# A change to a kernel

A Trainium2 kernel in Tile for eight cores. Each change is traced through the code before it is run; then its result is given, and at the end why.

## The inputs

From the reference program:

~~~python
kernel_name = 'mk_recurrent_d1_jaxref_r8_742706'
~~~

The reference program's inputs, by name, type and shape, before any split over the cores:

~~~text
L0_attn_hidden_states: bfloat16 [4, 512, 256]
L0_attn_in_proj_w: bfloat16 [1344, 256]
L0_attn_conv_w: bfloat16 [768, 4]
L0_attn_conv_b: bfloat16 [768]
L0_attn_dt_bias: bfloat16 [64]
L0_attn_A_log: bfloat16 [64]
L0_attn_D: bfloat16 [64]
L0_attn_norm_w: bfloat16 [512]
L0_attn_out_proj_w: bfloat16 [256, 512]
L0_ffn_w_gate_up: bfloat16 [2048, 256]
L0_ffn_w_proj: bfloat16 [256, 1024]
~~~

## The kernel

This version passes the check below.

~~~python
import numpy as np
import ml_dtypes
import concourse.bass as bass
from concourse import mybir
from concourse.libnrt import CoreAddress
from concourse.replica_groups import get_dma_mask_from_physical, logical_to_physical_core_id
BF = mybir.dt.bfloat16
F32 = mybir.dt.float32
ACT = mybir.ActivationFunctionType
OP = mybir.AluOpType
AX = mybir.AxisListType
G8 = [list(range(8))]
A8 = ("core_a", "core_b", "hbm")
def input_shard_spec():
    return {
        "L0_attn_hidden_states": (("core_a", "core_b"), None, None),
        "L0_ffn_w_gate_up": (A8, None),
        "L0_ffn_w_proj": (None, A8),
    }
LV = (64, 32, 16, 8, 4, 2)
def _route(arm, rank):
    base = arm.logical - arm.logical % 8
    src = logical_to_physical_core_id(arm.logical, arm.pa.node_id)
    dst = logical_to_physical_core_id(base + rank, arm.pa.node_id)
    a = CoreAddress.from_physical(dst)
    return {"pid": a.pnc, "routing_id": a.rid, "dma_engine_mask": get_dma_mask_from_physical(src, dst)}
def _decay_masks():
    k = np.arange(128)[:, None]
    s = np.arange(128)[None, :]
    c = [k > s]
    for m in LV[1:]:
        c.append((k > s) & (s % (2 * m) < m) & (k < 2 * m * (s // (2 * m)) + m))
    c.append((k == s + 1) & (s % 2 == 0))
    r = []
    for m in LV:
        t = np.arange(128)
        t = t[t % (2 * m) >= m][None, :]
        r.append((k >= 2 * m * (t // (2 * m)) + m) & (k <= t))
    r.append(k <= s)
    return np.concatenate(c + r, 1).astype(ml_dtypes.bfloat16)
def _pair_masks():
    s = np.arange(128)[:, None]
    t = np.arange(128)[None, :]
    c = [(s == t)]
    for m in LV[1:] + (1,):
        c.append((s // (2 * m) == t // (2 * m)) & (s % (2 * m) < m) & (t % (2 * m) >= m))
    return np.concatenate(c, 1).astype(ml_dtypes.bfloat16)
def kernel(tc, ins, outs):
    nc = tc.nc
    x_d = ins["L0_attn_hidden_states"]
    win_d = ins["L0_attn_in_proj_w"]
    cw_d = ins["L0_attn_conv_w"]
    cb_d = ins["L0_attn_conv_b"]
    out = outs[0]
    dm_d = nc.inline_tensor(_decay_masks(), name="dm_tab")
    pm_np = _pair_masks()
    pm_d = nc.inline_tensor(np.ascontiguousarray(pm_np[:, 128:]), name="pm_tab")
    id_np = np.concatenate([pm_np[:, :128], np.zeros((128, 1)), np.ones((128, 1))], 1).astype(ml_dtypes.bfloat16)
    id_d = nc.inline_tensor(id_np, name="id_tab")
    with tc.sbuf_pool(name="sb", bufs=1) as sb, tc.psum_pool(name="ps", bufs=4) as pp:
        def T(shape, dt, name):
            return sb.tile(shape, dt, name=name)
        def PS(shape=(128, 512), dt=F32, tag="pt"):
            return pp.tile(list(shape), dt, name=tag, tag=tag)
        wall = T([128, 8, 512], BF, "wall")
        wpj = T([128, 8, 256], BF, "wpj")
        Sx = T([128, 512], BF, "Sx")
        oall = [T([128, 8, 256], BF, f"oall{b}") for b in range(2)]
        with tc.manual_schedule():
            def load_w(eng, dst, g, q):
                eng.dma_start(
                    out=dst[64 * q:64 * q + 64, :, :],
                    in_=win_d[512 * g:512 * g + 512, :].rearrange("(h k q) d -> q h k d", k=4, q=2)[q],
                )
            xt = T([128, 4, 256], BF, "xt")
            nc.sync.dma_start(out=xt[:], in_=x_d[0].rearrange("(b p) d -> p b d", p=128))
            nc.scalar.preload_act_table_set("natural_log_exp_and_others")
            cwx = T([128, 4, 4], BF, "cwx")
            cwB = T([128, 2, 4], BF, "cwB")
            idt = T([128, 130], BF, "idt")
            nc.scalar.dma_start(out=idt[:], in_=id_d[:, :])
            winB = T([64, 5, 256], BF, "winB")
            winX = T([128, 4, 256], BF, "winX")
            winG = T([128, 4, 256], BF, "winG")
            nc.sync.dma_start(out=winB[:], in_=win_d[1024:1344, :].rearrange("(k p) d -> p k d", p=64))
            load_w(nc.sync, winX, 1, 0)
            load_w(nc.gpsimd, winX, 1, 1)
            for q in range(2):
                nc.gpsimd.dma_start(out=cwx[64 * q:64 * q + 64], in_=cw_d[0:512, :].rearrange("(h k q) i -> q h k i", k=4, q=2)[q])
            nc.gpsimd.dma_start(out=cwB[:], in_=cw_d[512:768, :].rearrange("(k p) i -> p k i", p=128))
            cbr = T([1, 768], BF, "cbr")
            nc.scalar.dma_start(out=cbr[:], in_=cb_d[:].unsqueeze(0))
            alog = T([128, 64], BF, "alog")
            nc.scalar.dma_start(out=alog[:], in_=ins["L0_attn_A_log"][:].unsqueeze(0).broadcast_to([128, 64]))
            dtb = T([1, 64], BF, "dtb")
            nc.scalar.dma_start(out=dtb[:], in_=ins["L0_attn_dt_bias"][:].unsqueeze(0))
            fw = T([128, 12, 64], BF, "fw")
            nc.sync.dma_start(out=fw[:, 0:8, :], in_=ins["L0_ffn_w_gate_up"].rearrange("(r p) (g e) -> p r g e", p=128, e=64))
            nc.sync.dma_start(out=fw[:, 8:12, :], in_=ins["L0_ffn_w_proj"].rearrange("(r p) (g e) -> p r g e", p=128, e=64))
            dm = T([128, 1408], BF, "dm")
            nc.sync.dma_start(out=dm[:], in_=dm_d[:, :])
            wout = T([128, 2, 512], BF, "wout")
            nc.sync.dma_start(out=wout[:], in_=ins["L0_attn_out_proj_w"].rearrange("(r p) c -> p r c", p=128))
            load_w(nc.sync, winG, 0, 0)
            load_w(nc.sync, winG, 0, 1)
            pm = T([128, 768], BF, "pm")
            nc.sync.dma_start(out=pm[:], in_=pm_d[:, :])
            cbB = T([128, 2], BF, "cbB")
            dsk = T([128, 64], BF, "dsk")
            nc.sync.dma_start(out=cbB[:], in_=cb_d[512:768].rearrange("(k p) -> p k", p=128))
            nc.sync.dma_start(out=dsk[:], in_=ins["L0_attn_D"][:].unsqueeze(0).broadcast_to([128, 64]))
            nw = T([128, 4], BF, "nw")
            for q in range(2):
                nc.sync.dma_start(out=nw[64 * q:64 * q + 64, :], in_=ins["L0_attn_norm_w"].rearrange("(h k q) -> q h k", k=4, q=2)[q])
            with tc.collective(replica_groups=G8, shared_outs=[wall[:], wpj[:], Sx[:], oall[0][:], oall[1][:]], sems=9) as cc:
                _body(nc, tc, sb, T, PS, cc, locals())
def _body(nc, tc, sb, T, PS, cc, L):
    (xt, idt, winB, winX, winG, cwx, cwB, cbB, dtb, alog, cbr, dm, fw, dsk, pm, wout, nw, wall, wpj, Sx, oall, out) = (
        L[n] for n in "xt idt winB winX winG cwx cwB cbB dtb alog cbr dm fw dsk pm wout nw wall wpj Sx oall out".split())
    sem_w, sem_p, sem_s, *sem_o = cc.sems
    V, P, A = nc.vector, nc.gpsimd, nc.scalar
    ident = idt[:, 0:128]
    def bc(ap, n):
        return ap.unsqueeze(1).broadcast_to([128, n, 64])
    def ph(ap):
        return ap.rearrange("s b (p h) -> s b p h", h=64)
    def ph1(ap):
        return ap.rearrange("s (p h) -> s p h", h=64)
    def wb(w2):
        return w2.unsqueeze(2).broadcast_to([128, 2, 8, 64])
    ep = T([128, 4], F32, "ep")
    V.memset(ep[:, 0:1], 1e-5)
    V.memset(ep[:, 1:2], float(np.finfo(np.float32).eps))
    mh = T([128, 2], F32, "mh")
    V.memset(mh[:], -0.5)
    ones = T([128, 256], BF, "ones")
    V.memset(ones[:], 1.0)
    def warm(n, tag="pt"):
        pwm = PS(tag=tag)
        for _ in range(n):
            nc.tensor.matmul(pwm[:, 0:256], lhsT=ones[:, 0:128], rhs=ones[:], start=True, stop=True)
    warm(15)
    pid_v = V.partition_id()
    half_v = pid_v % 2
    own = [nc.s_assert_within(half_v * 2 + b, 0, 3) for b in range(2)]
    def xown(b):
        return xt[:, bass.ds(own[b], 1), :].rearrange("p a d -> p (a d)") if b < 2 else xt[:, 1, :]
    st = T([128, 3, 6], F32, "st")
    mv = [T([128, n, 2], F32, f"mv{n}") for n in (2, 1)]
    rs = [T([128, n], F32, f"rs{n}") for n in (2, 1)]
    def rstd(i):
        rl = T([128, 2 - i], F32, f"rl{i}")
        A.activation(out=rl[:], in_=mv[i][:, :, 1], func=ACT.Ln, bias=ep[:, 0:1])
        A.activation(out=rs[i][:], in_=rl[:], func=ACT.Exp, scale=-0.5)
    for b in range(2):
        V.bn_stats(out=st[:, b, :], in_=xown(b))
    for b in range(2):
        V.bn_aggr(out=mv[0][:, b, :], in_=st[:, b, :])
    rstd(0)
    V.bn_stats(out=st[:, 2, :], in_=xown(2))
    V.bn_aggr(out=mv[1][:, 0, :], in_=st[:, 2, :])
    rstd(1)
    cwf = T([128, 6, 4], F32, "cwf")
    dgB = T([128, 2, 4, 128], BF, "dgB")
    dgX = [T([128, 4, 128], BF, f"dgX{k}") for k in range(4)]
    def diag(eng, k, i):
        o = dgB[:, k - 4, i, :] if k >= 4 else dgX[k][:, i, :]
        eng.tensor_scalar(out=o, in0=ident, scalar1=cwf[:, k, i:i + 1], scalar2=None, op0=OP.mult)
    flag = T([128, 1], F32, "flag")
    V.tensor_copy(flag[:], idt[:, bass.ds(128 + half_v, 1)])
    P.tensor_copy(cwf[:, 0:4], cwx[:])
    cbf = T([128, 2], F32, "cbf")
    xn = T([128, 3, 256], BF, "xn")
    rsh = T([128, 1], F32, "rsh")
    def normalize(b):
        V.tensor_scalar(out=xn[:, b, :], in0=xown(b), scalar1=mv[b // 2][:, b % 2, 0:1], scalar2=rsh[:] if b == 2 else rs[0][:, b:b + 1], op0=OP.subtract, op1=OP.mult)
    for b in range(2):
        normalize(b)
    V.tensor_tensor(out=rsh[:], in0=rs[1][:], in1=flag[:], op=OP.mult)
    V.tensor_copy(cwf[:, 4:6], cwB[:])
    normalize(2)
    for i in range(3):
        diag(V, 5, i)
    for i in range(4):
        diag(P, 3, i)
    for k in (2, 1):
        for i in range(4):
            diag(P, k, i)
    P.tensor_copy(cbf[:], cbB[:])
    diag(P, 0, 3)
    nwf = T([128, 4], F32, "nwf")
    P.tensor_copy(nwf[:], nw[:])
    absum = T([128, 12], F32, "absum")
    scb = T([128, 12], BF, "scb")
    rsc = T([128, 12], F32, "rsc")
    qr = T([128, 12, 64], BF, "qr")
    qw = T([128, 12, 64], BF, "qw")
    winT = T([128, 2, 512], BF, "winT")
    wgT = T([128, 2, 512], BF, "wgT")
    winBT = T([128, 2, 320], BF, "winBT")
    xnT = T([128, 2, 260], BF, "xnT")
    def copy(eng, out, in_):
        if eng is A:
            A.copy(out=out, in_=in_)
        else:
            eng.tensor_copy(out, in_)
    def w_tr(src, m, n, tag="pt", between=()):
        pt = PS((128, 2, 512), BF, tag)
        for k in range(n):
            if k < len(between):
                between[k]()
            for kd in range(2):
                nc.tensor.transpose(pt[:, kd, m * k:m * k + m], src[:, k, kd * 128:kd * 128 + 128], ident[0:m, 0:m])
        return pt
    ptB = w_tr(winB, 64, 5)
    A.copy(out=winBT[:], in_=ptB[:, :, 0:320])
    for i in range(4):
        A.activation(out=dgB[:, 0, i, :], in_=ident, func=ACT.Copy, scale=cwf[:, 4, i:i + 1])
    pt = PS((128, 2, 512), BF)
    def xn_tr(b):
        for kd in range(2):
            nc.tensor.transpose(pt[:, kd, b * 128:b * 128 + 128], xn[:, b, kd * 128:kd * 128 + 128], ident)
    def halo_tr():
        for kd in range(2):
            nc.tensor.transpose(pt[:, kd, 256:288], xn[96:128, 2, kd * 128:kd * 128 + 128], ident[96:128, 96:128])
    ptX = w_tr(winX, 128, 4, between=(lambda: xn_tr(0), lambda: xn_tr(1), halo_tr))
    pz = PS((128, 2, 64), tag="py")
    nc.tensor.matmul(pz[:], lhsT=ones[0:1, 0:128], rhs=dtb[0:1, :].unsqueeze(1).broadcast_to([1, 2, 64]), start=True, stop=False)
    pcx = [PS(tag="py") for b in range(2)]
    def bias(b):
        nc.tensor.matmul(pcx[b][:], lhsT=ones[0:1, 0:128], rhs=cbr[0:1, 0:512].rearrange("o (h p) -> o p h", p=8), start=True, stop=False)
    bias(0)
    V.tensor_copy(xnT[:, :, 4:260], pt[:, :, 0:256])
    V.tensor_copy(xnT[:, :, 1:4], pt[:, :, 285:288])
    V.tensor_copy(winT[:], ptX[:])
    for b in range(2):
        for kd in range(2):
            nc.tensor.matmul(pz[:, b, :], lhsT=xnT[:, kd, 4 + 128 * b:132 + 128 * b], rhs=winBT[:, kd, 256:320], start=False, stop=b == 1 and kd == 1)
    az = T([128, 2, 64], F32, "az")
    A.activation(out=az[:], in_=pz[:], func=ACT.Abs)
    eA = T([128, 64], F32, "eA")
    A.activation(out=eA[:], in_=alog[:], func=ACT.Exp)
    ez = T([128, 2, 64], F32, "ez")
    A.activation(out=ez[:], in_=az[:], func=ACT.Exp, scale=-1.0)
    lz = T([128, 2, 64], F32, "lz")
    A.activation(out=lz[:], in_=ez[:], func=ACT.Ln, bias=1.0)
    xbB = T([128, 2, 260], BF, "xbB")
    xbX = T([128, 4, 260], BF, "xbX")
    pxk = {}
    def proj(k):
        px = pxk[k] = PS()
        for kd in range(2):
            lhsT = winBT[:, kd, 128 * (k - 4):128 * (k - 3)] if k >= 4 else winT[:, kd, 128 * k:128 * k + 128]
            nc.tensor.matmul(px[:, 0:259], lhsT=lhsT, rhs=xnT[:, kd, 1:260], start=kd == 0, stop=kd == 1)
    def proj_out(k, eng):
        copy(eng, xbB[:, k - 4, 1:260] if k >= 4 else xbX[:, k, 1:260], pxk[k][:, 0:259])
    proj(5)
    proj(4)
    for k in range(4):
        if k == 3:
            bias(1)
        proj(k)
    proj_out(5, V)
    proj_out(4, V)
    for k in range(4):
        proj_out(k, A)
    dtf = T([128, 2, 64], F32, "dtf")
    dt = T([128, 2, 64], BF, "dt")
    dA = T([128, 2, 2, 64], BF, "dA")
    V.scalar_tensor_tensor(out=dtf[:], in0=pz[:], scalar=0.0, in1=lz[:], op0=OP.max, op1=OP.add)
    for q in range(2):
        V.scalar_tensor_tensor(out=dA[:, :, q, :], in0=dtf[:], scalar=-1.0, in1=bc(eA[:], 2), op0=OP.mult, op1=OP.mult)
    P.tensor_copy(dt[:], dtf[:])
    dA2 = dA[:, :, 0, :]
    wE = T([128, 2, 2, 64], BF, "wE")
    wL = T([128, 7, 2, 64], BF, "wL")
    sfx = dm[:, 0:128]
    pw = PS((128, 4, 128))
    nc.tensor.matmul(pw[:, 0, 0:64], lhsT=sfx, rhs=dA[:, 0, 0, :], start=True, stop=False)
    nc.tensor.matmul(pw[:, 0, 0:64], lhsT=ones[:, 0:128], rhs=dA[:, 1, 0, :], start=False, stop=True)
    nc.tensor.matmul(pw[:, 0, 64:128], lhsT=sfx, rhs=dA[:, 1, 0, :], start=True, stop=True)
    nc.tensor.matmul(pw[:, 1, 0:64], lhsT=sfx, rhs=dA[:, 0, 0, :], start=True, stop=True)
    nc.tensor.matmul(pw[:, 1, 64:128], lhsT=ones[:, 0:128], rhs=dA[:, 0, 0, :], start=True, stop=True)
    nc.tensor.matmul(pw[:, 2, :], lhsT=dm[0:64, 0:128], rhs=dA[0:64, :, 0, :], start=True, stop=True)
    nc.tensor.matmul(pw[:, 3, :], lhsT=dm[:, 128:256], rhs=dA2, start=True, stop=True)
    pw2 = PS((128, 4, 128))
    for j in range(4):
        nc.tensor.matmul(pw2[:, j, :], lhsT=dm[:, 128 * (j + 2):128 * (j + 3)], rhs=dA2, start=True, stop=True)
    pw3 = PS((128, 4, 128))
    nc.tensor.matmul(pw3[:, 0, :], lhsT=dm[:, 768:896], rhs=dA2, start=True, stop=True)
    pwt = []
    for b in range(2):
        p_ = PS(tag=("pt", "py")[b])
        nc.tensor.matmul(p_[:], lhsT=dA[:, b].rearrange("k q h -> k (q h)"), rhs=dm[:, 896:1408], start=True, stop=True)
        pwt.append(p_)
    A.activation(out=wE[:], in_=pw[:, 0:2, :].rearrange("p i (b h) -> p i b h", b=2), func=ACT.Exp)
    A.activation(out=wL[:, 0:2], in_=pw[:, 2:4, :].rearrange("p i (b h) -> p i b h", b=2), func=ACT.Exp)
    A.activation(out=wL[:, 2:6], in_=pw2[:].rearrange("p i (b h) -> p i b h", b=2), func=ACT.Exp)
    A.activation(out=wL[:, 6], in_=pw3[:, 0, :].rearrange("p (b h) -> p b h", b=2), func=ACT.Exp)
    wT = []
    for b in range(2):
        w_ = T([128, 512], BF, f"wT{b}")
        A.activation(out=w_[:], in_=pwt[b][:], func=ACT.Exp)
        wT.append(w_)
    A.preload_act_table_set("silu_and_others")
    MAGIC = 12582912.0
    V.tensor_reduce(out=absum[:], in_=fw[:], axis=AX.X, op=OP.add, apply_absolute_value=True)
    diag(V, 5, 3)
    V.tensor_scalar(out=scb[:], in0=absum[:], scalar1=1.0 / 64, scalar2=1e-8, op0=OP.mult, op1=OP.max)
    diag(V, 0, 0)
    V.reciprocal(out=rsc[:], in_=scb[:])
    diag(V, 0, 1)
    V.tensor_tensor(out=qr[:], in0=fw[:], in1=rsc[:].unsqueeze(2).broadcast_to([128, 12, 64]), op=OP.mult)
    diag(V, 0, 2)
    V.tensor_scalar(out=qr[:], in0=qr[:], scalar1=-1.0, scalar2=1.0, op0=OP.max, op1=OP.min)
    V.tensor_scalar(out=qr[:], in0=qr[:], scalar1=MAGIC, scalar2=-MAGIC, op0=OP.add, op1=OP.add)
    for gs in (slice(0, 8), slice(8, 12)):
        V.tensor_tensor(out=qw[:, gs], in0=qr[:, gs], in1=scb[:, gs].unsqueeze(2).broadcast_to([128, gs.stop - gs.start, 64]), op=OP.mult)
    BC = T([128, 2, 256], BF, "BC")
    pbc = PS((128, 2, 256), tag="py")
    BT, CT = BC[:, 0, :], BC[:, 1, :]
    for j in (1, 0):
        for i in range(4):
            nc.tensor.matmul(pbc[:, j, :], lhsT=dgB[:, j, i, :], rhs=xbB[:, j, 1 + i:257 + i], start=i == 0, stop=i == 3)
    xs = T([128, 2, 512], BF, "xs")
    ptq = PS((128, 8, 128), BF)
    qs = T([128, 768], BF, "qs")
    qf = qw[:].rearrange("p g e -> p (g e)")
    def tr_q(part):
        for i in (range(4), range(4, 6))[part]:
            kd, r = (i // 2, i % 2) if part == 0 else (0, 0)
            c = r * 256 + kd * 128 if part == 0 else 512 + (i - 4) * 128
            nc.tensor.transpose(ptq[:, i, :], qf[:, c:c + 128], ident)
    for b in range(2):
        for k in (3, 2, 1, 0):
            for i in range(4):
                nc.tensor.matmul(pcx[b][:, 128 * k:128 * k + 128], lhsT=xbX[:, k, 1 + i + 128 * b:129 + i + 128 * b], rhs=dgX[k][:, i, :], start=False, stop=k == 0 and i == 3)
    tr_q(0)
    A.activation(out=xs[:, 0, :], in_=pcx[0][:], func=ACT.Silu)
    A.activation(out=BC[:, 1, :], in_=pbc[:, 1, :], func=ACT.Silu, bias=cbf[:, 1:2])
    A.activation(out=xs[:, 1, :], in_=pcx[1][:], func=ACT.Silu)
    A.activation(out=BC[:, 0, :], in_=pbc[:, 0, :], func=ACT.Silu, bias=cbf[:, 0:1])
    xdt = T([128, 2, 512], BF, "xdt")
    XE = T([128, 2, 512], BF, "XE")
    def state_in(b):
        V.tensor_tensor(out=ph1(XE[:, b, :]), in0=ph1(xdt[:, b, :]), in1=bc(wE[:, 0, b, :], 8), op=OP.mult)
    def x_dt(b):
        V.tensor_tensor(out=ph1(xdt[:, b, :]), in0=ph1(xs[:, b, :]), in1=bc(dt[:, b, :], 8), op=OP.mult)
    x_dt(0)
    V.tensor_copy(qs[:, 0:512], ptq[:, 0:4, :].rearrange("p a b -> p (a b)"))
    i_w = cc.remote_dma_broadcast_einops(wall[:], qs[:, 0:512], remote_sem=sem_w, repeat="R p f -> S p R f")
    state_in(0)
    x_dt(1)
    state_in(1)
    Xe = T([128, 512], BF, "Xe")
    P.tensor_tensor(out=ph1(Xe[:]), in0=ph1(xdt[:, 0, :]), in1=bc(wE[:, 1, 0], 8), op=OP.mult)
    woT = T([128, 4, 256], BF, "woT")
    pwo = PS((128, 4, 256), BF, "py")
    def tr_wo(r):
        for k in range(4):
            for q in range(2):
                nc.tensor.transpose(pwo[64 * q:64 * q + 64, k, r * 128:r * 128 + 128], wout[:, r, :].rearrange("m (h k q) -> m k q h", k=4, q=2)[:, k, q], ident)
    ptG = w_tr(winG, 128, 4)
    tr_q(1)
    tr_wo(0)
    pg = PS((128, 4, 128))
    nc.tensor.matmul(pg[:, 0:2, :], lhsT=BT[:, 0:128], rhs=CT, start=True, stop=True)
    nc.tensor.matmul(pg[:, 2, :], lhsT=BT[:, 128:256], rhs=CT[:, 128:256], start=True, stop=True)
    pb = PS((128, 2, 128), BF)
    for c in range(2):
        nc.tensor.transpose(pb[:, c, :], BT[:, 128 * c:128 * c + 128], ident)
    tr_wo(1)
    bc_ = T([128, 256], BF, "bc_")
    P.tensor_tensor(out=bc_[:], in0=BT, in1=CT, op=OP.mult)
    gd = T([128, 2], F32, "gd")
    Bt = T([128, 2, 128], BF, "Bt")
    Gs = T([128, 3, 128], BF, "Gs")
    Dx = T([128, 2, 512], BF, "Dx")
    A.copy(out=wgT[:], in_=ptG[:])
    A.copy(out=Gs[:], in_=pg[:, 0:3, :])
    A.copy(out=Bt[:], in_=pb[:])
    A.copy(out=qs[:, 512:768], in_=ptq[:, 4:6, :].rearrange("p a b -> p (a b)"))
    sg = T([128, 4, 256], BF, "sg")
    pgts = []
    for k2 in range(2):
        pgt = PS((128, 2, 256), tag="py")
        for k in range(2):
            for kd in range(2):
                nc.tensor.matmul(pgt[:, k, :], lhsT=wgT[:, kd, 256 * k2 + 128 * k:256 * k2 + 128 * k + 128], rhs=xnT[:, kd, 4:260], start=kd == 0, stop=kd == 1)
        pgts.append(pgt)
    def gate(k2):
        A.activation(out=sg[:, 2 * k2:2 * k2 + 2, :], in_=pgts[k2][:], func=ACT.Silu)
    gate(0)
    gate(1)
    psS = PS()
    for b in range(2):
        nc.tensor.matmul(psS[:], lhsT=Bt[:, b, :], rhs=XE[:, b, :], start=b == 0, stop=b == 1)
    Ss = T([128, 512], BF, "Ss")
    A.copy(out=Ss[:], in_=psS[:])
    for b in range(2):
        nc.tensor.matmul(pg[:, 3, b:b + 1], lhsT=bc_[:, 128 * b:128 * b + 128], rhs=ones[:, 0:1], start=True, stop=True)
    A.copy(out=gd[:], in_=pg[:, 3, 0:2])
    GM = [T([128, 6, 128], BF, f"GM{b}") for b in range(2)]
    wd = T([128, 2, 64], F32, "wd")
    wD = T([128, 2, 64], BF, "wD")
    junk = T([128, 4, 128], BF, "junk")
    def gmask(eng, b):
        eng.tensor_tensor(out=GM[b][:], in0=Gs[:, 2 * b, :].unsqueeze(1).broadcast_to([128, 6, 128]), in1=pm[:].rearrange("s (m t) -> s m t", t=128), op=OP.mult)
    X = [T([128, 2, 512], BF, f"X{j}") for j in range(7)]
    def build(j, eng):
        eng.tensor_tensor(out=ph(X[j][:]), in0=ph(xdt[:]), in1=wb(wL[:, j]), op=OP.mult)
    gmask(P, 1)
    build(6, P)
    for arm in tc.SwitchCoreId(engines=[mybir.EngineType.Pool], n=128):
        peer = _route(arm, (arm.logical % 8) ^ 1)
        assert peer["dma_engine_mask"].bit_count() == 16
        cc.remote_dma(Sx[:], Ss[:], remote_sem=sem_s, **peer)
    build(0, V)
    gmask(V, 0)
    build(1, V)
    build(2, V)
    build(3, V)
    build(4, V)
    def tsel(ap, m):
        return ap.rearrange("p k (n j) -> p k n j", j=2 * m)[:, :, :, m:2 * m]
    tt = {}
    def level_pair(j2, b):
        pj = PS((128, 2, 4, 64))
        for i in range(2):
            j = 2 * j2 + i
            m = LV[j]
            for k in range(4):
                if j == 0:
                    nc.tensor.matmul(pj[:, i, k, :], lhsT=X[0][0:64, b, 128 * k:128 * k + 128], rhs=Gs[0:64, 2 * b, 64:128], start=True, stop=True)
                else:
                    rhs = GM[b][:, j - 1, :].rearrange("s (n j) -> s n j", j=2 * m)[:, :, m:2 * m]
                    nc.tensor.matmul(pj[:, i, k, :].rearrange("c (n j) -> c n j", j=m), lhsT=X[j][:, b, 128 * k:128 * k + 128], rhs=rhs, start=True, stop=True)
        ev = sb.tile([128, 2, 4, 64], BF, name="ev", bufs=4)
        A.copy(out=ev[:], in_=pj[:])
        return ev
    def scale_pair(j2, b, ev):
        t_ = T([128, 2, 4, 64], BF, f"tt{j2}{b}")
        V.tensor_tensor(out=t_[:], in0=ev[:], in1=wT[b][:, 128 * j2:128 * j2 + 128].rearrange("c (i t) -> c i t", i=2).unsqueeze(2).broadcast_to([128, 2, 4, 64]), op=OP.mult)
        tt[j2, b] = t_
    hT = T([128, 8, 256], BF, "hT")
    hsq = T([128, 8, 256], BF, "hsq")
    def ffn(b, mm, mid=None):
        tk = slice(128 * b, 128 * b + 128)
        pgu = PS((128, 4, 128), tag="py" if (b, mm) in ((0, 0), (0, 1)) else "pt")
        for i, src in enumerate((mm, 4 + mm)):
            for j in range(2):
                for kd in range(2):
                    nc.tensor.matmul(pgu[:, 2 * i + j, :], lhsT=wall[:, src, kd * 256 + j * 128:kd * 256 + j * 128 + 128], rhs=xnT[:, kd, 4 + 128 * b:132 + 128 * b], start=kd == 0, stop=kd == 1)
        u = sb.tile([128, 2, 128], BF, name="u", bufs=3)
        A.activation(out=u[:], in_=pgu[:, 0:2, :], func=ACT.Silu)
        if mid:
            mid()
        h_ = hT[:, 2 * mm:2 * mm + 2, tk]
        V.tensor_tensor(out=h_, in0=u[:], in1=pgu[:, 2:4, :], op=OP.mult)
    def square(b, mm, eng=None):
        h_ = hT[:, 2 * mm:2 * mm + 2, 128 * b:128 * b + 128]
        if eng is A:
            A.activation(out=hsq[:, 2 * mm:2 * mm + 2, 128 * b:128 * b + 128], in_=h_, func=ACT.Square)
            return
        P.tensor_tensor(out=hsq[:, 2 * mm:2 * mm + 2, 128 * b:128 * b + 128], in0=h_, in1=h_, op=OP.mult)
    pys = {}
    def y_first(b):
        py = pys[b] = PS((128, 4, 128), tag="py")
        for k in range(4):
            ck = slice(128 * k, 128 * k + 128)
            nc.tensor.matmul(py[:, k, :], lhsT=Dx[:, b, ck], rhs=ident, start=k == 0, stop=False)
            nc.tensor.matmul(py[:, k, :].rearrange("c (n j) -> c n j", j=2)[:, :, 1], lhsT=X[6][:, b, ck], rhs=GM[b][:, 5, :].rearrange("s (n j) -> s n j", j=2)[:, :, 1], start=False, stop=False)
    def y_add(j2, b, js=None):
        for j in js or (2 * j2, 2 * j2 + 1):
            nc.tensor.matmul(tsel(pys[b][:], LV[j]), lhsT=ident, rhs=tt[j2, b][:, j % 2].rearrange("c k (n j) -> c k n j", j=LV[j]), start=False, stop=False)
    for b in range(2):
        P.tensor_scalar(out=wd[:, b, :], in0=dtf[:, b, :], scalar1=gd[:, b:b + 1], scalar2=None, op0=OP.mult)
        P.tensor_tensor(out=wD[:, b, :], in0=wd[:, b, :], in1=dsk[:], op=OP.add)
        P.tensor_tensor(out=ph1(Dx[:, b, :]), in0=ph1(xs[:, b, :]), in1=bc(wD[:, b, :], 8), op=OP.mult)
    ev00 = level_pair(0, 0)
    ev01 = level_pair(0, 1)
    scale_pair(0, 0, ev00)
    cc.wait_inc(sem_w, i_w, acquire=[wall[:]])
    ffn(0, 0)
    build(5, V)
    ffn(0, 1)
    scale_pair(0, 1, ev01)
    ev10 = level_pair(1, 0)
    ev11 = level_pair(1, 1)
    scale_pair(1, 0, ev10)
    scale_pair(1, 1, ev11)
    i_p = cc.remote_dma_broadcast_einops(wpj[:], qs[:, 512:768], remote_sem=sem_p, repeat="R p f -> S p R f")
    ffn(0, 2)
    for mm in range(2):
        square(0, mm)
    ev20 = level_pair(2, 0)
    scale_pair(2, 0, ev20)
    cc.wait_inc(sem_s, 16, acquire=[Sx[:]])
    cc.wait_inc(sem_p, i_p, acquire=[wpj[:]])
    Sp = T([128, 2, 512], BF, "Sp")
    A.activation(out=Sp[:, 0, :], in_=Sx[:], func=ACT.Copy, scale=flag[:, 0:1])
    V.tensor_tensor(out=ph1(Sp[:, 1, :]), in0=ph1(Sp[:, 0, :]), in1=bc(wE[:, 1, 1], 8), op=OP.mult)
    ffn(0, 3)
    ev21 = level_pair(2, 1)
    y_first(0)
    for j2 in range(3):
        y_add(j2, 0)
    t0, hgs, pos, t1s = [], [], [], []
    vv = T([128, 4], F32, "vv")
    iv = T([128, 4], F32, "iv")
    gg = T([128, 2, 256], F32, "gg")
    def add_level(j, b, eng=V):
        o = tsel(t0[b][:], LV[j])
        eng.tensor_tensor(out=o, in0=o, in1=tt[j // 2, b][:, j % 2].rearrange("c k (n j) -> c k n j", j=LV[j]), op=OP.add)
    def prev_y(b):
        p0 = PS((128, 4, 128))
        for k in range(4):
            if b == 1:
                nc.tensor.matmul(p0[:, k, :], lhsT=Xe[:, 128 * k:128 * k + 128], rhs=Gs[:, 1, :], start=k == 0, stop=False)
        for k in range(4):
            nc.tensor.matmul(p0[:, k, :], lhsT=Sp[:, b, 128 * k:128 * k + 128], rhs=CT[:, 128 * b:128 * b + 128], start=b == 0, stop=b == 0 or k == 3)
        return p0
    def prev_scale(b, p0, eng=V):
        t_ = T([128, 4, 128], BF, f"t0{b}")
        eng.tensor_tensor(out=t_[:], in0=p0[:], in1=wT[b][:, 384:512].unsqueeze(1).broadcast_to([128, 4, 128]), op=OP.mult)
        t0.append(t_)
    def y_out(b):
        nc.tensor.matmul(pys[b][:], lhsT=ident, rhs=t0[b][:], start=False, stop=True)
    def hg_out(b):
        hg = T([128, 4, 128], BF, f"hg{b}")
        V.tensor_tensor(out=hg[:], in0=pys[b][:], in1=sg[:, :, 128 * b:128 * b + 128], op=OP.mult)
        hgs.append(hg)
    pf = [PS((128, 2, 256), tag="py") for b in range(2)]
    def down(b, ms):
        for m in ms:
            nc.tensor.matmul(pf[b][:, 0, :], lhsT=hT[:, m, 128 * b:128 * b + 128], rhs=wpj[:, m, :], start=m == 0, stop=m == 7)
    def power(i):
        P.tensor_tensor(out=iv[:, i:i + 1], in0=vv[:, i:i + 1], in1=mh[:, 0:1], op=OP.pow)
    def ffn_norm(b):
        pq = PS((128, 2, 256))
        for m in range(8):
            nc.tensor.matmul(pq[:, 0, 0:1], lhsT=hsq[:, m, 128 * b:128 * b + 128], rhs=ones[:, 0:1], start=m == 0, stop=m == 7)
        return pq
    def ffn_power(b, pq):
        V.tensor_scalar(out=vv[:, b:b + 1], in0=pq[:, 0, 0:1], scalar1=1.0 / 1024, scalar2=float(np.finfo(np.float32).eps), op0=OP.mult, op1=OP.add)
        power(b)
    def y_norm(b):
        pgr = PS((128, 4, 128))
        for k in range(4):
            nc.tensor.matmul(pgr[:, 0, :], lhsT=hgs[b][:, k, :], rhs=hgs[b][:, k, :], start=k == 0, stop=k == 3)
        V.tensor_tensor_reduce(out=junk[:, 2 + b, :], in0=pgr[:, 0, :], in1=ident, scale=1.0 / 512, scalar=1e-5, op0=OP.mult, op1=OP.add, accum_out=vv[:, 2 + b:3 + b])
        power(2 + b)
    def y_norm_sq(b):
        hq = T([128, 4, 128], BF, f"hq{b}")
        A.activation(out=hq[:], in_=hgs[b][:], func=ACT.Square)
        pgr = PS((128, 4, 128))
        for k in range(4):
            nc.tensor.matmul(pgr[:, 0, 0:1], lhsT=hq[:, k, :], rhs=ones[:, 0:1], start=k == 0, stop=k == 3)
        V.tensor_scalar(out=vv[:, 2 + b:3 + b], in0=pgr[:, 0, 0:1], scalar1=1.0 / 512, scalar2=1e-5, op0=OP.mult, op1=OP.add)
        power(2 + b)
    def y_proj(b):
        po = PS((128, 2, 256))
        for k in range(4):
            nc.tensor.matmul(po[:, 0, :], lhsT=hgs[b][:, k, :], rhs=woT[:, k, :], start=k == 0, stop=k == 3)
        pos.append(po)
    def ffn_out(b):
        A.activation(out=gg[:, b, :], in_=pf[b][:, 0, :], func=ACT.Silu, scale=iv[:, b:b + 1])
    def finish_a(b):
        t1 = T([128, 256], BF, f"t1{b}")
        V.scalar_tensor_tensor(out=t1[:], in0=pos[b][:, 0, :], scalar=iv[:, 2 + b:3 + b], in1=gg[:, b, :], op0=OP.mult, op1=OP.mult)
        t1s.append(t1)
    def finish_b(b):
        o_t = T([128, 256], BF, f"o_t{b}")
        V.tensor_tensor(out=o_t[:], in0=t1s[b][:], in1=xown(b), op=OP.add)
        cuts = ((0, 64, 128), (0, 40, 72, 104, 128))[b]
        for h in range(len(cuts) - 1):
            rows = slice(cuts[h], cuts[h + 1])
            i_o = cc.remote_dma_broadcast_einops(oall[b][rows], o_t[rows], remote_sem=sem_o[2 * b + h], repeat="R p f -> S p R f")
            cc.wait_inc(sem_o[2 * b + h], i_o, acquire=[oall[b][rows]])
            (nc.scalar if b == 1 and h % 2 else nc.sync).dma_start(out=out.rearrange("b (h t p) d -> p t (b h) d", p=128, t=2, h=2)[rows, b], in_=oall[b][rows])
    square(0, 2, A)
    square(0, 3, A)
    for k in range(4):
        A.activation(out=woT[:, k, :], in_=pwo[:, k, :], func=ACT.Copy, scale=nwf[:, k:k + 1])
    p00 = prev_y(0)
    p01 = prev_y(1)
    prev_scale(0, p00)
    scale_pair(2, 1, ev21)
    prev_scale(1, p01)
    add_level(4, 1, P)
    ffn(1, 0, lambda: (y_out(0), hg_out(0)))
    down(0, range(8))
    q0 = ffn_norm(0)
    add_level(0, 1)
    ffn_power(0, q0)
    y_proj(0)
    add_level(1, 1)
    add_level(2, 1)
    y_norm_sq(0)
    square(1, 0, A)
    ffn_out(0)
    add_level(3, 1)
    finish_a(0)
    ffn(1, 1)
    square(1, 1)
    finish_b(0)
    ffn(1, 2)
    ffn(1, 3)
    square(1, 2, A)
    square(1, 3, A)
    y_first(1)
    y_add(2, 1, (5,))
    y_out(1)
    down(1, range(4))
    hg_out(1)
    down(1, range(4, 5))
    q1 = ffn_norm(1)
    ffn_power(1, q1)
    down(1, range(5, 6))
    y_norm(1)
    down(1, range(6, 8))
    ffn_out(1)
    y_proj(1)
    finish_a(1)
    finish_b(1)
~~~

## The check

Each version is built for the chip and then run in the instruction-level simulator with its race detector on. The run must end, and the outputs must be finite and agree with the reference within bounds. A version can fail by a data race, a semaphore race, a deadlock, NaN or inf, wrong values, a read of memory that it has not written, or a refusal by the build. The simulator fills memory that was never written with NaN and refuses most reads of bytes that still belong to an earlier tile. Tile gives a tile its slot at its first write; tiles of one tag take their slots in the order in which the code first writes them, while other ready work may be reordered; a deadlock over slots is found when the kernel is built.

## Change 1, to the kernel above

~~~diff
--- before.py
+++ after.py
@@ -187,7 +187,6 @@
         for i in range(4):
             diag(P, k, i)
     P.tensor_copy(cbf[:], cbB[:])
-    diag(P, 0, 3)
     nwf = T([128, 4], F32, "nwf")
     P.tensor_copy(nwf[:], nw[:])
     absum = T([128, 12], F32, "absum")
@@ -293,6 +292,7 @@
         p_ = PS(tag=("pt", "py")[b])
         nc.tensor.matmul(p_[:], lhsT=dA[:, b].rearrange("k q h -> k (q h)"), rhs=dm[:, 896:1408], start=True, stop=True)
         pwt.append(p_)
+    A.activation(out=dgX[0][:, 3, :], in_=ident, func=ACT.Copy, scale=cwf[:, 0, 3:4])
     A.activation(out=wE[:], in_=pw[:, 0:2, :].rearrange("p i (b h) -> p i b h", b=2), func=ACT.Exp)
     A.activation(out=wL[:, 0:2], in_=pw[:, 2:4, :].rearrange("p i (b h) -> p i b h", b=2), func=ACT.Exp)
     A.activation(out=wL[:, 2:6], in_=pw2[:].rearrange("p i (b h) -> p i b h", b=2), func=ACT.Exp)
@@ -336,6 +336,7 @@
             for i in range(4):
                 nc.tensor.matmul(pcx[b][:, 128 * k:128 * k + 128], lhsT=xbX[:, k, 1 + i + 128 * b:129 + i + 128 * b], rhs=dgX[k][:, i, :], start=False, stop=k == 0 and i == 3)
     tr_q(0)
+    tr_q(1)
     A.activation(out=xs[:, 0, :], in_=pcx[0][:], func=ACT.Silu)
     A.activation(out=BC[:, 1, :], in_=pbc[:, 1, :], func=ACT.Silu, bias=cbf[:, 1:2])
     A.activation(out=xs[:, 1, :], in_=pcx[1][:], func=ACT.Silu)
@@ -349,8 +350,8 @@
     x_dt(0)
     V.tensor_copy(qs[:, 0:512], ptq[:, 0:4, :].rearrange("p a b -> p (a b)"))
     i_w = cc.remote_dma_broadcast_einops(wall[:], qs[:, 0:512], remote_sem=sem_w, repeat="R p f -> S p R f")
+    x_dt(1)
     state_in(0)
-    x_dt(1)
     state_in(1)
     Xe = T([128, 512], BF, "Xe")
     P.tensor_tensor(out=ph1(Xe[:]), in0=ph1(xdt[:, 0, :]), in1=bc(wE[:, 1, 0], 8), op=OP.mult)
@@ -361,7 +362,6 @@
             for q in range(2):
                 nc.tensor.transpose(pwo[64 * q:64 * q + 64, k, r * 128:r * 128 + 128], wout[:, r, :].rearrange("m (h k q) -> m k q h", k=4, q=2)[:, k, q], ident)
     ptG = w_tr(winG, 128, 4)
-    tr_q(1)
     tr_wo(0)
     pg = PS((128, 4, 128))
     nc.tensor.matmul(pg[:, 0:2, :], lhsT=BT[:, 0:128], rhs=CT, start=True, stop=True)
@@ -371,7 +371,6 @@
         nc.tensor.transpose(pb[:, c, :], BT[:, 128 * c:128 * c + 128], ident)
     tr_wo(1)
     bc_ = T([128, 256], BF, "bc_")
-    P.tensor_tensor(out=bc_[:], in0=BT, in1=CT, op=OP.mult)
     gd = T([128, 2], F32, "gd")
     Bt = T([128, 2, 128], BF, "Bt")
     Gs = T([128, 3, 128], BF, "Gs")
@@ -416,6 +415,7 @@
         assert peer["dma_engine_mask"].bit_count() == 16
         cc.remote_dma(Sx[:], Ss[:], remote_sem=sem_s, **peer)
     build(0, V)
+    V.tensor_tensor(out=bc_[:], in0=BT, in1=CT, op=OP.mult)
     gmask(V, 0)
     build(1, V)
     build(2, V)
@@ -481,8 +481,8 @@
     ev01 = level_pair(0, 1)
     scale_pair(0, 0, ev00)
     cc.wait_inc(sem_w, i_w, acquire=[wall[:]])
+    build(5, V)
     ffn(0, 0)
-    build(5, V)
     ffn(0, 1)
     scale_pair(0, 1, ev01)
     ev10 = level_pair(1, 0)
@@ -494,11 +494,11 @@
     for mm in range(2):
         square(0, mm)
     ev20 = level_pair(2, 0)
-    scale_pair(2, 0, ev20)
     cc.wait_inc(sem_s, 16, acquire=[Sx[:]])
     cc.wait_inc(sem_p, i_p, acquire=[wpj[:]])
     Sp = T([128, 2, 512], BF, "Sp")
-    A.activation(out=Sp[:, 0, :], in_=Sx[:], func=ACT.Copy, scale=flag[:, 0:1])
+    V.tensor_scalar(out=Sp[:, 0, :], in0=Sx[:], scalar1=flag[:, 0:1], scalar2=None, op0=OP.mult)
+    scale_pair(2, 0, ev20)
     V.tensor_tensor(out=ph1(Sp[:, 1, :]), in0=ph1(Sp[:, 0, :]), in1=bc(wE[:, 1, 1], 8), op=OP.mult)
     ffn(0, 3)
     ev21 = level_pair(2, 1)
@@ -616,9 +616,8 @@
     down(1, range(4, 5))
     q1 = ffn_norm(1)
     ffn_power(1, q1)
-    down(1, range(5, 6))
     y_norm(1)
-    down(1, range(6, 8))
+    down(1, range(5, 8))
     ffn_out(1)
     y_proj(1)
     finish_a(1)
~~~

### Trace

1. The hunks, in order.
 - `diag(P, 0, 3)` goes. `A.activation(out=dgX[0][:, 3, :], ...)` appears after the `pwt` loop: SBUF `dgX0`, `cwf`.
 - `tr_q(1)` moves up behind `tr_q(0)`: PSUM tile `ptq`, tag "pt", indices 4 and 5.
 - `x_dt(1)` moves before `state_in(0)`: `xdt`, `XE`.
 - `P.tensor_tensor(out=bc_[:], ...)` goes; a `V.tensor_tensor` with the same operands appears after `build(0, V)`.
 - `build(5, V)` moves before `ffn(0, 0)`: `X5`.
 - `Sp[:, 0, :]` moves from an activation to `V.tensor_scalar`; `scale_pair(2, 0, ev20)` moves behind it.
 - `y_norm(1)` now stands before `down(1, range(5, 8))`: tags "py" and "pt".

2. Is `dgX[0][:, 3, :]` written before its first read? `cwf[:, 0:4]` is written early by `P.tensor_copy(cwf[:, 0:4], cwx[:])`. The reader is the `pcx` loop at k=0, i=3 (`rhs=dgX[k][:, i, :]`), which stands after the new activation. Columns 0 to 2 still come from `diag(V, 0, 0..2)`, also above it. The operands are a bf16 SBUF input and a [128,1] fp32 scale, the same form as the `dgB[:, 0, i, :]` activations. Closed by the position of the `pcx` loop.

3. Does the earlier `tr_q(1)` harm `ptq`? The tile is 8 x 128 x 2 B = 2048 B, one bank. Its first write is still `tr_q(0)`, so the tag order is ptq, then ptG, as before. Indices 4 and 5 read `qf[:, 512:640]` and `qf[:, 640:768]`, written by the loop over `slice(8, 12)` above. The later `V.tensor_copy(qs[:, 0:512], ptq[:, 0:4, :]...)` and the ACT copy of `ptq[:, 4:6, :]` follow both transpose groups in the text. Tile tracks these accesses by bank, so the PE write and VectorE read are ordered. The transposes accumulate nothing, so cleared written-bits cost nothing.

4. `x_dt(1)` before `state_in(0)`: `xdt[:, 0]` is written by `x_dt(0)`, and `xdt[:, 1]` by `x_dt(1)` before `state_in(1)`. `xs[:, 1]` is written above by `A.activation(out=xs[:, 1, :], ...)`. No read is left early.

5. Who writes `bc_` before its first read? The tile is declared by `bc_ = T([128, 256], BF, "bc_")`, and the deleted line was its only earlier writer. The order of the text afterwards is: copies of `wgT`, `Gs`, `Bt`, `qs`; the gate matmuls; `psS`; `Ss`; then
`nc.tensor.matmul(pg[:, 3, b:b + 1], lhsT=bc_[:, 128 * b:128 * b + 128], rhs=ones[:, 0:1], ...)` for b=0 (columns 0 to 127) and b=1 (128 to 255); then `A.copy(out=gd[:], in_=pg[:, 3, 0:2])`.

6. Where does the new writer stand? After `gmask(P, 1)`, `build(6, P)`, the `SwitchCoreId` loop and `build(0, V)`. All of these follow the two matmuls. Could Tile turn the order round? Dependencies come from the order in which accesses are traced: the matmul's read precedes the write, so at most a write-after-read edge results, which holds the VectorE write behind the matmul. No other line writes `bc_`; all 256 columns are unwritten when read, on every schedule.

7. What follows from that read? Tile gives a slot at the first write, and here the read comes before it; in memory those bytes were never written and hold the NaN fill. NaN would pass to `pg[:, 3, 0:2]`, `gd`, `wd`, `wD`, `Dx`, `y_first` and the output. The read itself comes first.

8. Remaining places. `build(5, V)` needs `xdt` and `wL[:, 5]`, both written long before. `Sp[:, 0]` by VectorE reads `Sx` after `cc.wait_inc(sem_s, 16, acquire=[Sx[:]])`, with an fp32 [128,1] scalar, and `Sp[:, 1]` follows it. `ev` has four slots: ev20 takes ev00's and ev21 takes ev01's, whose readers stand earlier in the text, so delaying `scale_pair(2, 0, ev20)` closes no cycle.

9. In the tail, `down(1, ...)` still runs m = 0 to 7, start at 0, stop at 7, into `pf[1]`, a "py" bank, while `pgr` is a separate "pt" bank. Their zero regions do not meet. `ffn_out(1)` still follows m=7.

10. The other moves close. The `bc_` read ahead of its only write is certain on every schedule and is met before its NaN could reach an output. The forecast is a failure on a read of memory never written.

Verdict before the run: it reads memory that it has not written, or goes out of bounds (chance of passing: 3 in 100).

### Result

The version read memory that it had not written, or went out of bounds.

~~~text
concourse.bass_interp.WorkerFailure: Worker process crashed during simulation: 1 (exit code 1), 2 (exit code 1), 3 (exit code 1), 4 (exit code 1), 5 (exit code 1), 6 (exit code 1), 7 (exit code 1), 8 (exit code 1)
Worker 1 raised RuntimeError: Attempt to read data for sbuf tensor bc__463 (id: 78) accessed memory that's uninitialized
(The other workers' errors are in this exception's `raised`, and on stderr.)
~~~

## Trying a fix

Steps 5 and 6 found this fault: `bc__463` is the tile `bc_`, read by the `pg[:, 3, b:b + 1]` matmuls before its only write behind `build(0, V)`. The VectorE product must precede them; the deleted line's place suffices, since both operands exist there.

~~~diff
--- before.py
+++ after.py
@@ -372,4 +372,5 @@
     tr_wo(1)
     bc_ = T([128, 256], BF, "bc_")
+    V.tensor_tensor(out=bc_[:], in0=BT, in1=CT, op=OP.mult)
     gd = T([128, 2], F32, "gd")
     Bt = T([128, 2, 128], BF, "Bt")
@@ -416,5 +417,4 @@
         cc.remote_dma(Sx[:], Ss[:], remote_sem=sem_s, **peer)
     build(0, V)
-    V.tensor_tensor(out=bc_[:], in0=BT, in1=CT, op=OP.mult)
     gmask(V, 0)
     build(1, V)
~~~

All 256 columns of `bc_` are now written before the two matmuls, from `BC` halves that both Silu activations wrote earlier. VectorE reaches the product after `state_in(1)` and waits there only on ScalarE, so no cycle with TensorE arises. No tile, slot or semaphore is added. The remaining risk is a fault in another hunk that the early stop hid, such as the later `Sp` or tail order; none shows in the code. Chance of passing: 92 in 100.

The patched version passed the check.

The pass confirms that `bc_`'s missing producer was the fault and that the hunks run together in the check, though it tests no hunk alone; the patched version was not run on a chip. The patch cures the fault and keeps the product on VectorE. It gives up only the placement behind `build(0, V)`. The two matmuls and the `gd` copy could instead move below that write, ahead of the `wd` loop.

## Why change 1 failed

The check's ban on reading unwritten memory decides, together with the rule that dependencies follow the order in which the code is traced: a read gets a producer only from a write above it. Before the change, the GpSimd product stood above the matmuls, so they waited for it.

The result on a chip, which was not run, would be harmed: the matmuls would take whatever SBUF held, and `gd` scales `wd`, which feeds `wD`, `Dx` and the output.

The trace in hindsight. The forecast was right. Step 6 decided it, resting on step 5's account of the text order. Step 7's ranking holds too: the read was refused before any NaN was reported. The pass of the patched version, which keeps the remaining moves, settles for the check the places closed in steps 2, 3, 4, 8 and 9, as they run together.

To carry over. When a change moves a write of a tile further down, on the same engine or another, find in the code's order every read that needs the bytes it writes and check that each still stands below the write, since Tile takes dependencies from that order and will not carry a later write back to an earlier read.
